# A change to a kernel

A Trainium2 kernel in raw Bass. Each change is traced through the code before it is run; then its result is given, and at the end why.

## The inputs

The reference program's inputs, by name, type and shape:

~~~text
x: float32 [4, 1024, 256]
ctx_768: float32 [4, 77, 192]
L0_attn_wq: float32 [256, 256]
L0_attn_wk: float32 [256, 256]
L0_attn_wv: float32 [256, 256]
L0_attn_wo: float32 [256, 256]
L0_xattn_Wq: float32 [256, 1024]
L0_xattn_Wk: float32 [192, 1024]
L0_xattn_Wv: float32 [192, 1024]
L0_xattn_Wo: float32 [1024, 256]
L0_xattn_bo: float32 [256]
L0_ffn_Wr: float32 [256, 8]
L0_ffn_br: float32 [8]
L0_ffn_W1: float32 [8, 256, 1024]
L0_ffn_b1: float32 [8, 1024]
L0_ffn_W2: float32 [8, 1024, 256]
L0_ffn_b2: float32 [8, 256]
~~~

## The kernel

This version passes the check below. Parts that the changes do not touch are left out, as marked.

~~~python
from contextlib import ExitStack
# ... lines 2 to 7 stand in the diff
ACT = mybir.ActivationFunctionType
AX = mybir.AxisListType.X
P = 128
EPS = 1e-5
NORM_MIN = 64.0
DENOM_MIN = 1e-6
def decoder_layer(nc, x, ctx_in, wq, wk, wv, wo, Wq, Wk, Wv, Wo, bo, Wr, br, W1, b1, W2, b2, out):
    B, N, C = x.shape
    H = 16
    D = C // H
    S = 32
    NK, CE = ctx_in.shape[1:]
    CEH = CE // 2
    INNER = Wq.shape[1]
    E, _, FF = W1.shape
    T = N // P
    CT = C // P
    G = H // 4
    QW = 512
    QH = N // QW
    QUADS = G * QH * T
    HP = H // 2
    FT = FF // P
    NKEY = H * NK
    PT = -(-NKEY // P)
    LAST = NKEY - (PT - 1) * P
    ctx = ExitStack()
    with ctx:
# ... lines 36 to 84 stand in the diff
        rstd = sb("rstd", [P, T])
# ... lines 86 to 93 stand in the diff
        xsum = sb("xsum", [P, CT])
        route_s = sb("route_s", [1, E])
        route_m = sb("route_m", [1, 8])
        route_i = sb("route_i", [1, 8], U32)
# ... lines 98 to 116 stand in the diff
            dve_step=1, batch_done=4,
# ... lines 118 to 126 stand in the diff
        def after(eng, name, n):
            assert 0 < n <= PER[name]
            eng.wait_ge(sem[name], n)
        def batch_end(eng):
# ... lines 131 to 140 stand in the diff
            for i, w in enumerate((wq, wk, wv)):
                sp.dma_start(w_nat[:, i], w.rearrange("(c p) i -> p c i", p=P)).then_inc(once["weights"], 16)
            sp.wait_ge(once["setup"], 1)
            for c in range(CT):
                for g in range(G):
                    sp.dma_start(wo_pad[:, c, g, :, 0:D], wo[c * P:(c + 1) * P, g * 4 * D:(g + 1) * 4 * D]
# ... lines 147 to 167 stand in the diff
                sp.dma_start(b1_rows[:, :], b1[bass.ds(e, 1)].rearrange("a (f p) -> (a f) p", p=P)).then_inc(sem["w_in"], 16)
                sp.dma_start(b2_sb[:, :], b2[bass.ds(e, 1)].to_broadcast([P, C])).then_inc(sem["w_in"], 16)
                sp.dma_start(W2_sb, W2[bass.ds(e, 1)].rearrange("a (f p) o -> p (a f) o", p=P)).then_inc(sem["w_in"], 16)
                for half in range(2):
                    t0 = half * T // 2
                    after(sp, "y_res", t0 + T // 2)
                    sp.dma_start(out[bass.ds(b, 1)].rearrange("a (t p) c -> p (a t) c", p=P)[:, t0:t0 + T // 2],
                                 x_res[:, t0:t0 + T // 2, :]).then_inc(sem["stored"], 16)
# ... lines 176 to 183 left out
        def _(pool):
            done = [0]
            def setup(ins):
                done[0] += 1
                ins.then_inc(once["setup"], 1)
                pool.wait_ge(once["setup"], done[0])
            setup(pool.memset(wo_pad, 0.0))
# ... lines 191 to 196 stand in the diff
                                     pattern=[[-S, 4], [0, S]], channel_multiplier=1))
# ... lines 198 to 215 stand in the diff
                for q in range(QUADS):
                    after(pool, "z_out", q + 1)
                    zt = root[:, q % NBUF, 2 * QW:4 * QW]
                    pool.tensor_tensor(zt, zt, zt, ALU.mult).then_inc(sem["z_sq"], 1)
                after(pool, "xhat", 2 * T)
                pool.tensor_tensor(x_res[:, :, :], x_res[:, :, :],
                                   bo_sb[:, None, :].to_broadcast([P, T, C]), ALU.add).then_inc(sem["bo_added"], 1)
# ... lines 223 to 228 left out
        def _(act):
# ... lines 230 to 233 left out
            for i in range(2):
                act.wait_ge(once["wtr"], 4 + i)
                act.activation(woT[:, 2 * i:2 * i + 2, :], PS[:, 3 + i, :].rearrange("p (g o) -> p g o", g=2),
                               ACT.Copy).then_inc(once["wtr_out"], 1)
            for i in range(4):
# ... lines 239 to 244 stand in the diff
                    act.activation(std[:, :], meanvar[:, :, 1], ACT.Sqrt, bias=EPS).then_inc(sem["std"], 1)
                def xT_out(i, t):
                    after(act, "tr", i * T + t + 1)
                    act.activation(xT[:, :, t * P:(t + 1) * P], PS[:, t % 2, 0:C].rearrange("p (c n) -> p c n", c=CT),
                                   ACT.Copy).then_inc(sem["xt"], 1)
                layer_norm_std(0)
                xT_out(0, 0)
                for t in range(T):
# ... lines 253 to 257 left out
                    src = PS[:, 2 + t % 2, :]
# ... lines 259 to 266 stand in the diff
                    after(act, "trq", f + 1)
                    act.activation(qT[:, g, half * 512:(half + 1) * 512], PS[:, f % 2, :], ACT.Copy
                                   ).then_inc(sem["q_ready"], 1)
# ... lines 270 to 281 left out
                for q in range(QUADS):
                    square(q)
# ... lines 284 to 305 stand in the diff
                def p_out(t, i):
                    n = min(4, PT - 4 * i)
                    after(act, "ptr", 3 * t + i + 1)
                    act.activation(pT[:, t % 2, 4 * i:4 * i + n, :],
                                   PS[:, 4 + (3 * t + i) % 2, 0:n * P].rearrange("p (i q) -> p i q", i=n), ACT.Copy
# ... lines 311 to 332 left out
                                   bias=b1_sb[:, f // 2:f // 2 + 1]).then_inc(sem["h_out"], 1)
# ... lines 334 to 339 stand in the diff
                    steps[0] += 1
                    ins.then_inc(sem["dve_step"], 1)
                    after(dve, "dve_step", steps[0])
                def tile_stats(src, t):
# ... lines 344 to 359 left out
                after(dve, "x_in", 16)
                for t in range(T - 1):
                    tile_stats(x_raw, t)
                step(tile_stats(x_raw, T - 1))
# ... lines 364 to 396 stand in the diff
                                      ).then_inc(sem["g_ready"], 1)
# ... lines 398 to 411 stand in the diff
                        after(dve, "pv", q - NBUF + 1)
# ... lines 413 to 430 stand in the diff
                                      ).then_inc(sem["o_res"], 1)
# ... lines 432 to 456 left out
                for t in range(T):
                    after(dve, "xsc", t + 1)
# ... lines 459 to 466 stand in the diff
                                      pmax[:, t % 2, :].rearrange("p (c h) -> p c h", c=4)[:, :, :, None]
                                      .to_broadcast([P, 4, 4, NK]), ALU.subtract).then_inc(sem["shifted"], 1)
# ... lines 469 to 487 left out
        def _(pe):
# ... lines 489 to 496 left out
            for i in range(2):
                for g in (2 * i, 2 * i + 1):
                    for o in range(CT):
                        last = pe.transpose(PS[:, 3 + i, (g % 2) * C + o * P:(g % 2) * C + (o + 1) * P],
                                            wo_pad[:, o, g].rearrange("p j s -> p (j s)"), ident[:, :])
                last.then_inc(once["wtr"], 1)
            for i in range(4):
                if i == 3:
                    pe.wait_ge(once["wtr_out"], 1)
                for h in (2 * i, 2 * i + 1):
                    for c in range(CT):
# ... lines 508 to 514 stand in the diff
                    if i * T + t >= 2:
                        after(pe, "xt", i * T + t - 1)
                    for c in range(CT):
                        last = pe.transpose(PS[:, t % 2, c * P:(c + 1) * P], x_hat[:, t, c * P:(c + 1) * P], ident[:, :])
                    last.then_inc(sem["tr"], 1)
                transpose_x(0, 0)
                for t in range(T):
# ... lines 522 to 532 left out
                    for c in range(CT):
                        last = pe.matmul(PS[:, 4 + t % 2, 0:C], xT[:, c, t * P:(t + 1) * P], wqkvT[:, c, 2 * C:3 * C],
                                         start=(c == 0), stop=(c == CT - 1))
                    last.then_inc(sem["v"], 1)
                after(pe, "nlow", 1)
                pe.transpose(PS[0:1, 6, 0:P], norm_low[:, :], ident[:, :]).then_inc(sem["nlowT"], 1)
                after(pe, "xt", T)
# ... lines 540 to 593 stand in the diff
                    for j in range(4):
                        mm = pe.matmul(acc[j * S:(j + 1) * S, :], v_aug[:, kt, 4 * g + j, :],
                                       root[:, q % NBUF, j * QW:(j + 1) * QW], start=False, stop=(kt == T - 1),
                                       skip_group_check=True)
                    mm.then_inc(sem["pv"], 1)
# ... lines 599 to 652 stand in the diff
                        after(pe, "o_res", t - 1)
                    for g in range(G):
# ... lines 655 to 661 stand in the diff
                def x_scores(t):
                    if t >= 1:
                        after(pe, "shifted", t)
# ... lines 665 to 671 stand in the diff
                    after(pe, "xnorm", t + 1)
                    for i in range(3):
                        if 3 * t + i >= 2:
                            after(pe, "pt_out", 3 * t + i - 1)
                        for k in range(4 * i, min(4 * i + 4, PT)):
                            n = P if k < PT - 1 else LAST
                            last = pe.transpose(PS[0:n, 4 + (3 * t + i) % 2, (k % 4) * P:(k % 4 + 1) * P],
                                                prob[:, t % 3, k * P:k * P + n], ident[:, :])
# ... lines 680 to 686 stand in the diff
                    for k in range(PT):
                        n = P if k < PT - 1 else LAST
                        last = pe.matmul(PS[:, 6 + t % 2, 0:C], pT[0:n, t % 2, k, :], Nb[0:n, k, :],
# ... lines 690 to 695 stand in the diff
# ... lines 696 to 741 left out
    for i, (shape, dtype) in enumerate(_OUTS):
# ... lines 743 to 747 left out
~~~

## The check

Each version is built for the chip and then run in the instruction-level simulator with its race detector on. The run must end, and the outputs must be finite and agree with the reference within bounds. A version can fail by a data race, a semaphore race, a deadlock, NaN or inf, wrong values, a read of memory that it has not written, or a refusal by the build. The simulator fills memory that was never written with NaN and refuses most reads of bytes that still belong to an earlier tile. The race detector takes semaphore waits and drains, with what follows from them, as order. Queue order serves between TensorE's matmuls and transposes, except in the row-tile case below; on another engine it does not order a compute instruction's write after an earlier compute instruction's read, whatever the distance. It also counts as data races, when nothing orders them, two engines on one PSUM bank and 32-partition quadrant, reads included; two matmuls from different row tiles of one tiling mode into one bank and quadrant; and two Pool instructions in which different Q7 cores both read or both write the same 16 partitions, the cores being counted from each operand's start partition. A wait on an engine's compute instruction covers its earlier compute instructions. Most reads of SBUF or PSUM bytes last written under another tensor's name are refused, padding included.

## Change 1, to the kernel above

~~~diff
--- before.py
+++ after.py
@@ -2,6 +2,7 @@
 import concourse.bass as bass
 from concourse import mybir
 F32 = mybir.dt.float32
+BF16 = mybir.dt.bfloat16
 I32 = mybir.dt.int32
 U32 = mybir.dt.uint32
 ALU = mybir.AluOpType
@@ -36,49 +37,61 @@
         def sb(name, shape, dt=F32):
             return ctx.enter_context(nc.sbuf_tensor(name, shape, dt))
         ident = sb("ident", [P, P])
+        ident16 = sb("ident16", [P, P], BF16)
         wqkvT = sb("wqkvT", [P, CT, 3 * C])
         woT = sb("woT", [P, G, C])
-        WqT = sb("WqT", [P, HP, C])
-        Wk_sb = sb("Wk_sb", [CEH, 2, INNER])
-        Wv_sb = sb("Wv_sb", [CEH, 2, INNER])
-        Wo_sb = sb("Wo_sb", [P, HP, C])
         Wr_sb = sb("Wr_sb", [P, CT, E])
         br_sb = sb("br_sb", [1, E])
         bo_sb = sb("bo_sb", [P, C])
         neg_block = sb("neg_block", [P, P])
         den_pick = sb("den_pick", [P, P])
-        row_mask = sb("row_mask", [P, 1])
         x_raw = sb("x_raw", [P, T, C])
         x_res = sb("x_res", [P, T, C])
         x_hat = sb("x_hat", [P, T, C])
         xT = sb("xT", [P, CT, N])
         arena_a = sb("arena_a", [P, T * 2 * H * S])
-        feat = arena_a[:, :].rearrange("p (t h s) -> p t h s", t=T, h=2 * H)
+        feat = arena_a[:, :].rearrange("p (w g t j s) -> p w g t j s", w=2, g=G, t=T, j=4)
         m_w = CT * NKEY
-        Mb = arena_a[:, 0:m_w].rearrange("p (c h k) -> p c h k", c=CT, h=H)
+        Mb = arena_a[:, 0:m_w].rearrange("p (c k) -> p c k", c=CT)
         Nb = arena_a[:, m_w:m_w + PT * C].rearrange("p (i o) -> p i o", i=PT)
         pT = arena_a[:, m_w + PT * C:m_w + PT * C + 2 * PT * P].rearrange("p (b i q) -> p b i q", b=2, i=PT)
         v_aug = sb("v_aug", [P, T, H, S])
+        NF, NS = D + 2, 6
+        KR = NS * NF
         arena_b = sb("arena_b", [P, 2 * G * N])
+        arena_s = sb("arena_s", [P, 7680])
         qT = arena_b[:, 0:G * N].rearrange("p (g n) -> p g n", g=G)
-        kT = arena_b[:, G * N:2 * G * N].rearrange("p (g n) -> p g n", g=G)
+        opT = (arena_b[:, G * N:2 * G * N].bitcast(BF16).rearrange("p (w j n) -> p w j n", w=2, j=4),
+               arena_s[:, 0:G * N].bitcast(BF16).rearrange("p (w j n) -> p w j n", w=2, j=4))
+        n_parts = 2 * T * 4 * KR // 2
+        parts = arena_s[:, G * N:G * N + n_parts].bitcast(BF16).rearrange(
+            "p (w x s f) -> p w x s f", w=2, x=T * 4, s=NS)
+        rest = sb("rest", [P, 2, T * 4, NF])
         hT = arena_b[:, :].rearrange("p (f n) -> p f n", f=FT)
         oT = sb("oT", [P, G, N])
         NBUF = 3
         arena_t = sb("arena_t", [P, NBUF * 4 * QW])
         root = arena_t[:, :].rearrange("p (b j q) -> p b (j q)", b=NBUF, j=4)
         sq = arena_t[:, 0:2 * 2 * C].rearrange("p (b c) -> p b c", b=2)
-        kx = arena_t[:, 0:HP * NK].rearrange("p (h k) -> p h k", h=HP)
-        vx = arena_t[:, HP * NK:2 * HP * NK].rearrange("p (h k) -> p h k", h=HP)
-        n_rows = arena_t[0:NK, 2 * HP * NK:2 * HP * NK + H * C].rearrange("p (h o) -> p h o", h=H)
+        Wq_nat = arena_a[:, 0:CT * INNER].rearrange("p (c i) -> p c i", c=CT)
+        Wk_sb = arena_a[0:CEH, 2048:4096].rearrange("p (c i) -> p c i", c=2)
+        Wv_sb = arena_a[0:CEH, 4096:6144].rearrange("p (c i) -> p c i", c=2)
+        Wo_sb = arena_a[:, 6144:8192].rearrange("p (h o) -> p h o", h=HP)
+        w_nat = arena_b[:, 0:3 * CT * C].rearrange("p (w c i) -> p w c i", w=3, c=CT)
+        wo_pad = arena_b[:, 2048:2048 + CT * G * P].rearrange("p (c g j s) -> p c g j s", c=CT, g=G, j=4)
+        WqT = arena_b[:, 4096:4096 + HP * C].rearrange("p (h c) -> p h c", h=HP)
+        ctxT = arena_b[0:CEH, 6144:6144 + 2 * B * NK].rearrange("p (c b k) -> p c b k", c=2, b=B)
+        ctx_sb = arena_b[0:NK, 3072:3072 + B * CE].rearrange("p (b c) -> p b c", b=B)
+        kx = arena_t[:, 0:HP * B * NK].rearrange("p (h b k) -> p h b k", h=HP, b=B)
+        vx = arena_t[:, HP * B * NK:2 * HP * B * NK].rearrange("p (h b k) -> p h b k", h=HP, b=B)
         prob = arena_t[:, 0:3 * NKEY].rearrange("p (b k) -> p b k", b=3)
         W1_sb = arena_t[:, 0:CT * FF].rearrange("p (c f) -> p c f", c=CT)
         W2_sb = arena_t[:, CT * FF:CT * FF + FT * C].rearrange("p (f o) -> p f o", f=FT)
         Gm = sb("Gm", [P, G, P])
-        norms = sb("norms", [P, T, 2 * H])
-        one_minus = sb("one_minus", [P, T, 2 * H])
-        inv = sb("inv", [P, T, 2 * H])
-        recip_den = sb("recip_den", [P, QW])
+        norms = sb("norms", [P, 2, G, T, 4])
+        one_minus = sb("one_minus", [P, 2, G, T, 4])
+        inv = sb("inv", [P, 2, G, T, 4])
+        recip_den = x_hat[:, 0:QW // C, :].rearrange("p t c -> p (t c)")
         stats = sb("stats", [P, T, 6])
         meanvar = sb("meanvar", [P, T, 2])
         std = sb("std", [P, T])
@@ -86,8 +99,6 @@
         norm_low = sb("norm_low", [P, 1])
         low1 = sb("low1", [1, 1])
         fast_flag = sb("fast_flag", [1, 1], I32)
-        ctx_sb = sb("ctx_sb", [NK, CE])
-        ctxT = sb("ctxT", [CEH, 2, NK])
         pmax = sb("pmax", [P, 2, H])
         psumr = sb("psumr", [P, 2, H])
         pinv = sb("pinv", [P, 2, H])
@@ -98,19 +109,25 @@
         b1_rows = sb("b1_rows", [FT, P])
         b1_sb = sb("b1_sb", [P, FT])
         b2_sb = sb("b2_sb", [P, C])
-        n_dram = nc.dram_tensor("n_rows_dram", (NKEY, C), F32, kind="Internal").ap()
+        n_dram = nc.dram_tensor("n_rows_dram", (B, NKEY, C), F32, kind="Internal").ap()
+        m_dram = nc.dram_tensor("m_cols_dram", (B, C, NKEY), F32, kind="Internal").ap()
+        n_stage = [oT[0:NK, :, :].rearrange("p g n -> p (g n)").rearrange("p (h o) -> p h o", h=H),
+                   arena_s[0:NK, 0:H * C].rearrange("p (h o) -> p h o", h=H)]
+        m_stage = arena_s[:, 0:B * NKEY].rearrange("p (b h k) -> p b h k", b=B, h=H)
+        SETS = (("n", 0, 0), ("m", 0, 1), ("n", 1, 0), ("m", 1, 1), ("n", 2, 0), ("n", 3, 1))
+        def stored_before(n, st):
+            return sum(which == st for _, _, which in SETS[:n])
         PS = ctx.enter_context(nc.psum_tensor("PS", [P, 8, 512], F32))
         PER = dict(
-            x_in=16, ctx_loaded=16, presets=4,
+            x_in=16, presets=4,
             stats=3, std=3, xhat=3 * T, tr=3 * T, xt=3 * T,
             qk=T, v=T, squares=T, qk_out=T, norm=T, v_out=T,
             nlow=1, nlowT=1, flag=1, scaled=2,
-            trq=2 * G, trk=2 * G, q_ready=2 * G, k_ready=2 * G, gmat=G, g_ready=G,
+            trq=2 * G, q_ready=2 * G, gmat=G, g_ready=G, split=G * 4, tr6=8 * G, op_ready=8 * G,
             sc_act=QUADS, sc_dve=QUADS, squared=QUADS, z_out=QUADS, z_sq=QUADS, rooted=QUADS, pv=QUADS,
-            acc_out=G * QH, den=G * QH, rden=G * QH, o_ready=G * QH,
+            acc_out=G * QH, den=G * QH, rden=2 * G * QH, o_ready=G * QH,
             oproj=T, o_res=T,
-            ctx_tr=1, ctx_t=1, kxp=2, vxp=2, kx_out=2, vx_out=2, mprod=8, m_out=8, nprod=HP, n_out=HP,
-            n_stored=16, n_in=32, bo_added=1,
+            mn_in=48, bo_added=1,
             xsc=T, xmax=T, shifted=T, xexp=T, xsum=T, xinv=T, xnorm=T, ptr=3 * T, pt_out=3 * T, xo=T, x_res=T,
             xs=1, rsc=1, route=1, w_in=64, b1_tr=1, b1_out=1, b2_added=1,
             h_prod=2 * FT, h_out=2 * FT, y=T, y_res=T, stored=32,
@@ -118,9 +135,9 @@
         )
         sem = {k: ctx.enter_context(nc.semaphore("s_" + k)) for k in PER}
         once = {k: ctx.enter_context(nc.semaphore("s_" + k)) for k in
-                ("weights", "setup", "wtr", "wtr_out")}
-        SETUP_STEPS = 17
-        PER["dve_step"] = 3 * (T + 2) + 3 + 6 + 3
+                ("weights", "setup", "wtr", "wtr_out", "kvx", "kvx_out", "mn", "m_out", "n_out", "stored0", "stored1")}
+        SETUP_STEPS = 13
+        PER["dve_step"] = 3 * (T + 2) + 3 + 6 + 3 + 5 * G
         go, gone = (ctx.enter_context(nc.semaphore("s_" + k)) for k in ("go", "gone"))
         first, last_sem = sem["x_in"].num, sem["batch_done"].num
         assert last_sem - first == len(sem) - 1
@@ -131,10 +148,7 @@
             eng.drain().then_inc(sem["batch_done"], 1)
             eng.wait_ge(go, 1)
             eng.sem_inc(gone, 1)
-        w_nat = arena_b[:, 0:4 * CT * C].rearrange("p (w c i) -> p w c i", w=4, c=CT)
-        wo_pad = arena_b[:, 4 * CT * C:4 * CT * C + CT * G * P].rearrange("p (c g j s) -> p c g j s", c=CT, g=G, j=4)
-        Wq_nat = arena_a[:, 0:CT * INNER].rearrange("p (c i) -> p c i", c=CT)
-        N_WEIGHT_DMAS = 3 + CT * G + 1 + 2 + 1 + 3
+        N_WEIGHT_DMAS = 3 + CT * G + 1 + 2 + 1 + 3 + 1
         block = ctx.enter_context(nc.Block())
         @block.sync
         def _(sp):
@@ -147,21 +161,35 @@
                                  .rearrange("p (j d) -> p j d", j=4)).then_inc(once["weights"], 16)
             sp.dma_start(Wq_nat, Wq.rearrange("(c p) i -> p c i", p=P)).then_inc(once["weights"], 16)
             for dst, w in ((Wk_sb, Wk), (Wv_sb, Wv)):
-                sp.dma_start(dst[:, :, :], w.rearrange("(c p) i -> p c i", p=CEH)).then_inc(once["weights"], 16)
-            sp.dma_start(Wo_sb[:, :, :], Wo.rearrange("(h p) o -> p h o", p=P)).then_inc(once["weights"], 16)
+                sp.dma_start(dst, w.rearrange("(c p) i -> p c i", p=CEH)).then_inc(once["weights"], 16)
+            sp.dma_start(Wo_sb, Wo.rearrange("(h p) o -> p h o", p=P)).then_inc(once["weights"], 16)
             sp.dma_start(Wr_sb[:, :, :], Wr.rearrange("(c p) e -> p c e", p=P)).then_inc(once["weights"], 16)
             sp.dma_start(br_sb[:, :], br.rearrange("(a e) -> a e", a=1)).then_inc(once["weights"], 16)
             sp.dma_start(bo_sb[:, :], bo.rearrange("(a c) -> a c", a=1).to_broadcast([P, C])).then_inc(once["weights"], 16)
+            sp.dma_start(ctx_sb, ctx_in.rearrange("b k c -> k b c")).then_inc(once["weights"], 16)
+            done_n, done_m = 0, 0
+            for kind, i, st in SETS:
+                if kind == "n":
+                    done_n += H // 2
+                    sp.wait_ge(once["n_out"], done_n)
+                    sp.dma_start(n_dram[i].rearrange("(h k) o -> k h o", h=H), n_stage[st]).then_inc(once[f"stored{st}"], 16)
+                else:
+                    done_m += H
+                    sp.wait_ge(once["m_out"], done_m)
+                    sp.dma_start(m_dram[:, i * P:(i + 1) * P, :].rearrange("b p k -> p b k"),
+                                 m_stage.rearrange("p b h k -> p b (h k)")).then_inc(once["stored1"], 16)
+            for st in range(2):
+                sp.wait_ge(once[f"stored{st}"], 16 * stored_before(len(SETS), st))
             with sp.Fori(0, B) as b:
                 sp.dma_start(x_raw[:, :, :], x[bass.ds(b, 1)].rearrange("a (t p) c -> p (a t) c", p=P)
                              ).then_inc(sem["x_in"], 16)
-                sp.dma_start(ctx_sb[:, :], ctx_in[bass.ds(b, 1)].rearrange("a k c -> (a k) c")).then_inc(sem["ctx_loaded"], 16)
-                after(sp, "n_out", HP)
-                sp.dma_start(n_dram.rearrange("(h k) o -> k h o", h=H), n_rows).then_inc(sem["n_stored"], 16)
-                after(sp, "n_stored", 16)
-                sp.dma_start(Nb[:, 0:PT - 1, :], n_dram[0:(PT - 1) * P, :].rearrange("(i p) o -> p i o", p=P)
-                             ).then_inc(sem["n_in"], 16)
-                sp.dma_start(Nb[0:LAST, PT - 1, :], n_dram[(PT - 1) * P:NKEY, :]).then_inc(sem["n_in"], 16)
+                after(sp, "split", 4 * G)
+                after(sp, "gmat", G)
+                sp.dma_start(Mb, m_dram[bass.ds(b, 1)].rearrange("a (c p) k -> p (a c) k", p=P)).then_inc(sem["mn_in"], 16)
+                sp.dma_start(Nb[:, 0:PT - 1, :], n_dram[bass.ds(b, 1), 0:(PT - 1) * P, :]
+                             .rearrange("a (i p) o -> p (a i) o", p=P)).then_inc(sem["mn_in"], 16)
+                sp.dma_start(Nb[0:LAST, PT - 1, :], n_dram[bass.ds(b, 1), (PT - 1) * P:NKEY, :]
+                             .rearrange("a p o -> (a p) o")).then_inc(sem["mn_in"], 16)
                 after(sp, "route", 1)
                 e = sp.value_load(route_i[0:1, 0:1], min_val=0, max_val=E - 1)
                 sp.dma_start(W1_sb, W1[bass.ds(e, 1)].rearrange("a (c p) f -> p (a c) f", p=P)).then_inc(sem["w_in"], 16)
@@ -191,6 +219,7 @@
             setup(pool.memset(ident[:, :], 0.0))
             setup(pool.affine_select(out=ident[:, :], in_=ident[:, :], compare_op=ALU.not_equal, fill=1.0,
                                      base=0, pattern=[[-1, P]], channel_multiplier=1))
+            setup(pool.tensor_copy(ident16[:, :], ident[:, :]))
             setup(pool.memset(den_pick[:, :], 0.0))
             pick = den_pick[:, :].rearrange("p (j m) -> p j m", j=4)
             setup(pool.affine_select(out=pick, in_=pick, compare_op=ALU.not_equal, fill=1.0, base=-D,
@@ -198,18 +227,16 @@
             setup(pool.memset(neg_block[:, :], 0.0))
             for j in range(4):
                 setup(pool.memset(neg_block[j * S:(j + 1) * S, j * S:(j + 1) * S], -1.0))
-            setup(pool.memset(row_mask[:, :], 1.0))
-            for j in range(4):
-                setup(pool.affine_select(out=row_mask[:, :], in_=row_mask[:, :], compare_op=ALU.not_equal, fill=0.0,
-                                         base=-(j * S + D + 2), pattern=[[0, 1]], channel_multiplier=1))
             setup(pool.memset(v_aug[:, :, :, D:S].rearrange("p t h s -> p (t h) s"), 0.0))
             setup(pool.memset(v_aug[:, :, :, D:D + 1].rearrange("p t h s -> p (t h) s"), 1.0))
             assert done[0] == SETUP_STEPS
-            pool.wait_ge(once["wtr_out"], 9)
+            pool.wait_ge(once["m_out"], 2 * H)
+            pool.wait_ge(once["n_out"], B * H // 2)
             with pool.Fori(0, B) as b:
-                presets = ((feat[:, :, :, D + 3:S].rearrange("p t h s -> p (t h) s"), 0.0),
-                           (feat[:, :, :, D + 2:D + 3].rearrange("p t h s -> p (t h) s"), 1.0),
-                           (feat[:, :, 0:H, D + 1:D + 2], 1.0), (feat[:, :, H:2 * H, D:D + 1], 2.0))
+                flat = feat.rearrange("p w g t j s -> p (w g t j) s")
+                half = flat.shape[1] // 2
+                presets = ((flat[:, :, D + 3:S], 0.0), (flat[:, :, D + 2:D + 3], 1.0),
+                           (flat[:, 0:half, D + 1:D + 2], 1.0), (flat[:, half:2 * half, D:D + 1], 2.0))
                 for i, (places, value) in enumerate(presets):
                     pool.memset(places, value).then_inc(sem["presets"], 1)
                     after(pool, "presets", i + 1)
@@ -239,6 +266,28 @@
                 act.wait_ge(once["wtr"], 6 + i)
                 act.activation(WqT[:, 2 * i:2 * i + 2, :], PS[:, (5 + i) % 8, :].rearrange("p (g o) -> p g o", g=2),
                                ACT.Copy).then_inc(once["wtr_out"], 1)
+            for c in range(2):
+                act.wait_ge(once["wtr"], 10 + c)
+                act.activation(ctxT[:, c], PS[0:CEH, 1 + c, 0:B * NK].rearrange("p (b k) -> p b k", b=B), ACT.Copy
+                               ).then_inc(once["wtr_out"], 1)
+            for i in range(2 * HP):
+                act.wait_ge(once["kvx"], i + 1)
+                act.activation((kx, vx)[i // HP][:, i % HP], PS[:, i % 4, 0:B * NK].rearrange("p (b k) -> p b k", b=B),
+                               ACT.Copy).then_inc(once["kvx_out"], 1)
+            at, stored = 0, 0
+            for n, (kind, i, st) in enumerate(SETS):
+                if kind == "m":
+                    at += H
+                    continue
+                if stored_before(n, st):
+                    act.wait_ge(once[f"stored{st}"], 16 * stored_before(n, st))
+                for k in range(H // 2):
+                    at += 1
+                    act.wait_ge(once["mn"], at)
+                    heads = 4 * (k // 2) + k % 2
+                    act.activation(n_stage[st][:, heads:heads + 3:2, :],
+                                   PS[0:NK, 4 + k % 4, :].rearrange("p (h o) -> p h o", h=2), ACT.Copy
+                                   ).then_inc(once["n_out"], 1)
             with act.Fori(0, B) as b:
                 def layer_norm_std(i):
                     after(act, "stats", i + 1)
@@ -259,8 +308,8 @@
                     act.activation(sq[:, t % 2, :], src, ACT.Square).then_inc(sem["squares"], 1)
                     if t == 0:
                         after(act, "presets", 4)
-                    act.activation(feat[:, t, 0:H, 0:D], src[:, 0:C].rearrange("p (h d) -> p h d", h=H), ACT.Copy)
-                    act.activation(feat[:, t, H:2 * H, 0:D], src[:, C:2 * C].rearrange("p (h d) -> p h d", h=H),
+                    act.activation(feat[:, 0, :, t, :, 0:D], src[:, 0:C].rearrange("p (g j d) -> p g j d", g=G, j=4), ACT.Copy)
+                    act.activation(feat[:, 1, :, t, :, 0:D], src[:, C:2 * C].rearrange("p (g j d) -> p g j d", g=G, j=4),
                                    ACT.Copy, scale=-4.0).then_inc(sem["qk_out"], 1)
                 for f in range(2 * G):
                     half, g = f // G, f % G
@@ -284,22 +333,6 @@
                     if q >= 1:
                         take_root(q - 1)
                 take_root(QUADS - 1)
-                after(act, "ctx_tr", 1)
-                act.activation(ctxT[:, :, :], PS[0:CEH, 0, 0:2 * NK].rearrange("p (c k) -> p c k", c=2), ACT.Copy
-                               ).then_inc(sem["ctx_t"], 1)
-                for i in range(2):
-                    after(act, "kxp", i + 1)
-                    act.activation(kx[:, 4 * i:4 * i + 4, :], PS[:, 1 + i, 0:4 * NK].rearrange("p (h k) -> p h k", h=4),
-                                   ACT.Copy).then_inc(sem["kx_out"], 1)
-                for i in range(2):
-                    after(act, "vxp", i + 1)
-                    act.activation(vx[:, 4 * i:4 * i + 4, :], PS[:, 3 + i, 0:4 * NK].rearrange("p (h k) -> p h k", h=4),
-                                   ACT.Copy).then_inc(sem["vx_out"], 1)
-                for i in range(HP):
-                    after(act, "nprod", i + 1)
-                    act.activation(n_rows[:, 4 * (i // 2) + i % 2:4 * (i // 2) + i % 2 + 3:2, :],
-                                   PS[0:NK, 2 * (i // 2 % 2) + i % 2, :].rearrange("p (h o) -> p h o", h=2), ACT.Copy
-                                   ).then_inc(sem["n_out"], 1)
                 layer_norm_std(1)
                 for t in range(T):
                     xT_out(1, t)
@@ -334,6 +367,18 @@
                 batch_end(act)
         @block.vector
         def _(dve):
+            at = 0
+            for n, (kind, i, st) in enumerate(SETS):
+                if kind == "n":
+                    at += H // 2
+                    continue
+                if stored_before(n, st):
+                    dve.wait_ge(once[f"stored{st}"], 16 * stored_before(n, st))
+                for k in range(H):
+                    at += 1
+                    dve.wait_ge(once["mn"], at)
+                    dve.tensor_scalar(m_stage[:, :, k, :], PS[:, k % 4, 0:B * NK].rearrange("p (b k) -> p b k", b=B),
+                                      float(INNER // H) ** -0.5, None, ALU.mult).then_inc(once["m_out"], 1)
             with dve.Fori(0, B) as b:
                 steps = [0]
                 def step(ins):
@@ -364,33 +409,67 @@
                 layer_norm(0, x_raw)
                 for t in range(T):
                     after(dve, "squares", t + 1)
-                    dve.tensor_reduce(norms[:, t, :], sq[:, t % 2, :].rearrange("p (h d) -> p h d", d=D), AX, ALU.add
+                    dve.tensor_reduce(norms[:, :, :, t, :].rearrange("p w g j -> p (w g) j"),
+                                      sq[:, t % 2, :].rearrange("p (h j d) -> p h j d", j=4, d=D), AX, ALU.add
                                       ).then_inc(sem["norm"], 1)
                     after(dve, "v", t + 1)
                     dve.tensor_copy(v_aug[:, t, :, 0:D], PS[:, 4 + t % 2, 0:C].rearrange("p (h d) -> p h d", h=H)
                                     ).then_inc(sem["v_out"], 1)
                 after(dve, "norm", T)
-                dve.tensor_reduce(norm_low[:, :], norms[:, :, :].rearrange("p t h -> p (t h)"), AX, ALU.min
+                norms_flat, om_flat, inv_flat = (a[:, :, :, :, :].rearrange("p w g t j -> p (w g t j)")
+                                                 for a in (norms, one_minus, inv))
+                half_n = T * H
+                flat = feat.rearrange("p w g t j s -> p (w g t j) s")
+                dve.tensor_reduce(norm_low[:, :], norms_flat, AX, ALU.min
                                   ).then_inc(sem["nlow"], 1)
-                step(dve.tensor_scalar(one_minus[:, :, :], norms[:, :, :], -1.0, 1.0, ALU.mult, ALU.add))
-                step(dve.reciprocal(inv[:, :, :], one_minus[:, :, :]))
+                step(dve.tensor_scalar(om_flat, norms_flat, -1.0, 1.0, ALU.mult, ALU.add))
+                step(dve.reciprocal(inv_flat, om_flat))
                 after(dve, "presets", 4)
-                dve.tensor_copy(feat[:, :, 0:H, D], norms[:, :, 0:H])
-                step(dve.tensor_scalar(feat[:, :, H:2 * H, D + 1], norms[:, :, H:2 * H], 2.0, None, ALU.mult))
+                dve.tensor_copy(flat[:, 0:half_n, D], norms_flat[:, 0:half_n])
+                step(dve.tensor_scalar(flat[:, half_n:2 * half_n, D + 1], norms_flat[:, half_n:2 * half_n], 2.0, None, ALU.mult))
                 after(dve, "nlowT", 1)
                 step(dve.tensor_reduce(low1[:, :], PS[0:1, 6, 0:P], AX, ALU.min))
                 dve.tensor_scalar(fast_flag[:, :], low1[:, :], NORM_MIN, None, ALU.is_ge).then_inc(sem["flag"], 1)
                 after(dve, "qk_out", T)
-                for half in range(2):
-                    part = feat[:, half * T // 2:(half + 1) * T // 2, :, 0:D + 2].rearrange("p t h s -> p (t h) s")
-                    r = inv[:, half * T // 2:(half + 1) * T // 2, :].rearrange("p t h -> p (t h)")
-                    dve.tensor_tensor(part, part, r[:, :, None].to_broadcast([P, T // 2 * 2 * H, D + 2]), ALU.mult
-                                      ).then_inc(sem["scaled"], 1)
-                for f in range(2 * G):
-                    half, g = f // G, f % G
-                    after(dve, "trk", f + 1)
-                    dve.tensor_scalar(kT[:, g, half * 512:(half + 1) * 512], PS[:, 2 + f % 2, :], row_mask[:, 0:1],
-                                      None, ALU.mult).then_inc(sem["k_ready"], 1)
+                for w in range(2):
+                    part = flat[:, w * half_n:(w + 1) * half_n, 0:NF]
+                    dve.tensor_tensor(part, part, inv_flat[:, w * half_n:(w + 1) * half_n, None]
+                                      .to_broadcast([P, half_n, NF]), ALU.mult).then_inc(sem["scaled"], 1)
+                after(dve, "scaled", 2)
+                def group(g):
+                    return feat[:, :, g, :, :, 0:NF].rearrange("p w t j s -> p w (t j) s")
+                def high_q(g):
+                    f = group(g)[:, 0]
+                    dve.tensor_copy(parts[:, 0, :, 0:4:3, :], f[:, :, None, :].to_broadcast([P, T * 4, 2, NF])
+                                    ).then_inc(sem["dve_step"], 1)
+                    dve.tensor_copy(parts[:, 0, :, 5, :], f).then_inc(sem["dve_step"], 1)
+                    steps[0] += 2
+                def high_k(g):
+                    f = group(g)[:, 1]
+                    step(dve.tensor_copy(parts[:, 1, :, 0:3, :], f[:, :, None, :].to_broadcast([P, T * 4, 3, NF])))
+                def less_high(g):
+                    step(dve.tensor_tensor(rest[:, :, :, :], group(g), parts[:, :, :, 0, :], ALU.subtract))
+                def middle(g):
+                    dve.tensor_copy(parts[:, 0, :, 1:5:3, :], rest[:, 0, :, None, :].to_broadcast([P, T * 4, 2, NF])
+                                    ).then_inc(sem["split"], 1)
+                    dve.tensor_copy(parts[:, 1, :, 3:5, :], rest[:, 1, :, None, :].to_broadcast([P, T * 4, 2, NF])
+                                    ).then_inc(sem["split"], 1)
+                    after(dve, "split", 4 * g + 2)
+                def low(g):
+                    for w, m, l in ((0, 1, 2), (1, 3, 5)):
+                        dve.tensor_tensor(parts[:, w, :, l, :], rest[:, w], parts[:, w, :, m, :], ALU.subtract
+                                          ).then_inc(sem["split"], 1)
+                def operand_out(g, e):
+                    after(dve, "tr6", 8 * g + e + 1)
+                    dve.tensor_copy(opT[g % 2][0:KR, e // 4, e % 4, :], PS[0:KR, 7, :].bitcast(BF16)
+                                    ).then_inc(sem["op_ready"], 1)
+                high_q(0)
+                high_k(0)
+                less_high(0)
+                middle(0)
+                low(0)
+                for e in range(8):
+                    operand_out(0, e)
                 for g in range(G):
                     after(dve, "gmat", g + 1)
                     dve.tensor_tensor(Gm[:, g, :], PS[:, 4 + g % 2, 0:P], neg_block[:, :], ALU.mult
@@ -398,14 +477,17 @@
                 def acc_out(i):
                     g, qh = i // QH, i % QH
                     after(dve, "pv", T * (i + 1))
-                    dve.tensor_copy(oT[:, g, qh * QW:(qh + 1) * QW], PS[:, 6 + i % 2, :]).then_inc(sem["acc_out"], 1)
+                    dve.tensor_copy(oT[:, g, qh * QW:(qh + 1) * QW], PS[:, 6, :]).then_inc(sem["acc_out"], 1)
+                def recip(i, part):
+                    if part == 0:
+                        after(dve, "den", i + 1)
+                    cols = slice(part * QW // 2, (part + 1) * QW // 2)
+                    dve.reciprocal(recip_den[:, cols], PS[:, 7, cols]).then_inc(sem["rden"], 1)
                 def normalise(i):
                     g, qh = i // QH, i % QH
-                    after(dve, "den", i + 1)
-                    dve.reciprocal(recip_den[:, :], PS[:, 6 + i % 2, :]).then_inc(sem["rden"], 1)
-                    after(dve, "rden", i + 1)
+                    after(dve, "rden", 2 * i + 2)
                     part = oT[:, g, qh * QW:(qh + 1) * QW]
-                    dve.tensor_tensor(part, part, recip_den[:, :], ALU.mult).then_inc(sem["o_ready"], 1)
+                    dve.tensor_tensor(part, part, recip_den, ALU.mult).then_inc(sem["o_ready"], 1)
                 for q in range(QUADS):
                     after(dve, "sc_dve", q + 1)
                     if q >= NBUF:
@@ -413,18 +495,29 @@
                     dve.tensor_scalar(root[:, q % NBUF, 2 * QW:4 * QW],
                                       PS[:, 4:6, :].rearrange("p j q -> p (j q)"), 0.0, 1.0, ALU.max, ALU.add
                                       ).then_inc(sem["z_out"], 1)
-                    if q >= T and q % T == 3:
+                    at, g = q % (QH * T), q // (QH * T)
+                    prev = g * QH - 2
+                    if q >= T and q % T == 1:
                         acc_out(q // T - 1)
-                    if q >= T and q % T == 5:
-                        normalise(q // T - 1)
-                acc_out(G * QH - 1)
-                normalise(G * QH - 1)
-                for i in range(8):
-                    c, odd, hh = i // 4, i // 2 % 2, i % 2
-                    after(dve, "mprod", i + 1)
-                    dve.tensor_scalar(Mb[:, c, 8 * hh + odd:8 * hh + odd + 7:2, :],
-                                      PS[:, i, 0:4 * NK].rearrange("p (h k) -> p h k", h=4),
-                                      float(INNER // H) ** -0.5, None, ALU.mult).then_inc(sem["m_out"], 1)
+                    if g:
+                        if at in (0, 1):
+                            recip(prev, at)
+                        if at in (3, 4):
+                            recip(prev + 1, at - 3)
+                        if at in (2, 5):
+                            normalise(prev + (at == 5))
+                    if g + 1 < G:
+                        for when, make in ((2, high_q), (5, high_k), (6, less_high), (7, middle), (7, low)):
+                            if at == when:
+                                make(g + 1)
+                        if at >= 8:
+                            operand_out(g + 1, at - 8)
+                for i in (G * QH - 2, G * QH - 1):
+                    if i % 2:
+                        acc_out(i)
+                    recip(i, 0)
+                    recip(i, 1)
+                    normalise(i)
                 for t in range(T):
                     after(dve, "oproj", t + 1)
                     dve.tensor_tensor(x_res[:, t, :], PS[:, 4 + t % 2, 0:C], x_raw[:, t, :], ALU.add
@@ -459,8 +552,6 @@
                     dve.tensor_reduce(pmax[:, t % 2, :].rearrange("p (c h) -> p c h", c=4), sc(t), AX, ALU.max
                                       ).then_inc(sem["xmax"], 1)
                     after(dve, "xmax", t + 1)
-                    if t == 0:
-                        after(dve, "n_stored", 16)
                     if t >= 3:
                         after(dve, "ptr", 3 * (t - 2))
                     dve.tensor_tensor(prob[:, t % 3, :].rearrange("p (c h k) -> p c h k", c=4, h=4), sc(t),
@@ -508,7 +599,47 @@
                         last = pe.transpose(PS[:, (5 + i) % 8, (h % 2) * C + c * P:(h % 2) * C + (c + 1) * P],
                                             Wq_nat[:, c, h * P:(h + 1) * P], ident[:, :])
                 last.then_inc(once["wtr"], 1)
-            pe.wait_ge(once["wtr_out"], 9)
+            pe.wait_ge(once["wtr_out"], 3)
+            for c in range(2):
+                for b in range(B):
+                    last = pe.transpose(PS[0:CEH, 1 + c, b * NK:(b + 1) * NK], ctx_sb[:, b, c * CEH:(c + 1) * CEH],
+                                        ident[0:NK, 0:NK])
+                last.then_inc(once["wtr"], 1)
+            pe.wait_ge(once["wtr_out"], 11)
+            for i in range(2 * HP):
+                if i >= 4:
+                    pe.wait_ge(once["kvx_out"], i - 3)
+                w, hp = (Wk_sb, Wv_sb)[i // HP], i % HP
+                for c in range(2):
+                    last = pe.matmul(PS[:, i % 4, 0:B * NK], w[:, c, hp * P:(hp + 1) * P],
+                                     ctxT[:, c].rearrange("p b k -> p (b k)"), start=(c == 0), stop=(c == 1))
+                last.then_inc(once["kvx"], 1)
+            pe.wait_ge(once["kvx_out"], 2 * HP)
+            n_done, m_done = 0, 0
+            for kind, i, st in SETS:
+                if kind == "n":
+                    for k in range(H // 2):
+                        if n_done >= 4:
+                            pe.wait_ge(once["n_out"], n_done - 3)
+                        odd = k % 2
+                        for h in range(2):
+                            hp = 2 * (k // 2) + h
+                            last = pe.matmul(PS[0:NK, 4 + k % 4, h * C:(h + 1) * C],
+                                             vx[64 * odd:64 * odd + 64, hp, i, :], Wo_sb[64 * odd:64 * odd + 64, hp, :],
+                                             start=True, stop=True)
+                        last.then_inc(once["mn"], 1)
+                        n_done += 1
+                else:
+                    for h in range(H):
+                        if m_done >= 4:
+                            pe.wait_ge(once["m_out"], m_done - 3)
+                        odd = h % 2
+                        pe.matmul(PS[:, h % 4, 0:B * NK], WqT[64 * odd:64 * odd + 64, h // 2, i * P:(i + 1) * P],
+                                  kx[64 * odd:64 * odd + 64, h // 2].rearrange("p b k -> p (b k)"),
+                                  start=True, stop=True).then_inc(once["mn"], 1)
+                        m_done += 1
+            pe.wait_ge(once["m_out"], 2 * H)
+            pe.wait_ge(once["n_out"], B * H // 2)
             with pe.Fori(0, B) as b:
                 def transpose_x(i, t):
                     after(pe, "xhat", i * T + t + 1)
@@ -540,54 +671,62 @@
                 after(pe, "qk_out", T)
                 for f in range(2 * G):
                     half, g = f // G, f % G
-                    if g == 0:
-                        after(pe, "scaled", half + 1)
+                    if f == 0:
+                        after(pe, "scaled", 1)
                     if f >= 2:
                         after(pe, "q_ready", f - 1)
                     for i in range(T // 2):
                         last = pe.transpose(PS[:, f % 2, i * P:(i + 1) * P],
-                                            feat[:, half * T // 2 + i, 4 * g:4 * g + 4, :].rearrange("p h s -> p (h s)"),
-                                            ident[:, :])
+                                            feat[:, 0, g, half * T // 2 + i].rearrange("p j s -> p (j s)"), ident[:, :])
                     last.then_inc(sem["trq"], 1)
-                    if f >= 2:
-                        after(pe, "k_ready", f - 1)
-                    for i in range(T // 2):
-                        last = pe.transpose(PS[:, 2 + f % 2, i * P:(i + 1) * P],
-                                            feat[:, half * T // 2 + i, H + 4 * g:H + 4 * g + 4, :]
-                                            .rearrange("p h s -> p (h s)"), ident[:, :])
-                    last.then_inc(sem["trk"], 1)
                 after(pe, "v_out", T)
+                after(pe, "scaled", 2)
                 for g in range(G):
                     if g >= 2:
                         after(pe, "g_ready", g - 1)
                     for t in range(T):
                         last = pe.matmul(PS[:, 4 + g % 2, 0:P],
-                                         feat[:, t, H + 4 * g:H + 4 * g + 4, :].rearrange("p h s -> p (h s)"),
+                                         feat[:, 1, g, t].rearrange("p j s -> p (j s)"),
                                          v_aug[:, t, 4 * g:4 * g + 4, :].rearrange("p h s -> p (h s)"),
                                          start=(t == 0), stop=(t == T - 1))
                     last.then_inc(sem["gmat"], 1)
+                def turn_operand(g, e):
+                    if e == 0:
+                        after(pe, "split", 4 * g + 4)
+                    if g or e:
+                        after(pe, "op_ready", 8 * g + e)
+                    if g > 1 and e == 0:
+                        after(pe, "rden", 4 * (g - 1))
+                    for t in range(T):
+                        last = pe.transpose(PS[0:KR, 7, :].bitcast(BF16)[:, t * P:(t + 1) * P],
+                                            parts[:, e // 4, 4 * t + e % 4].rearrange("p s f -> p (s f)"), ident16[:, :])
+                    last.then_inc(sem["tr6"], 1)
+                after(pe, "flag", 1)
+                for e in range(8):
+                    turn_operand(0, e)
                 after(pe, "q_ready", 2 * G)
-                after(pe, "k_ready", 2 * G)
                 after(pe, "g_ready", G)
                 def scores(q):
                     g, qh, kt = q // (QH * T), q // T % QH, q % T
                     if q >= 2:
                         after(pe, "squared", q - 1)
+                    if q % (QH * T) == 0:
+                        after(pe, "op_ready", 8 * (g + 1))
                     for j in range(4):
                         if j == 2 and q >= 1:
                             after(pe, "z_out", q)
                         bank = 2 * (q % 2) + j if j < 2 else 2 + j
-                        mm = pe.matmul(PS[:, bank, :], kT[j * S:(j + 1) * S, g, kt * P:(kt + 1) * P],
-                                       qT[j * S:(j + 1) * S, g, qh * QW:(qh + 1) * QW], start=True, stop=True)
+                        mm = pe.matmul(PS[:, bank, :], opT[g % 2][0:KR, 1, j, kt * P:(kt + 1) * P],
+                                       opT[g % 2][0:KR, 0, j, qh * QW:(qh + 1) * QW], start=True, stop=True)
                         if j % 2:
                             mm.then_inc(sem["sc_act" if j == 1 else "sc_dve"], 1)
                 def weigh(q):
                     g, qh, kt = q // (QH * T), q // T % QH, q % T
                     i = q // T
-                    acc = PS[:, 6 + i % 2, :]
+                    acc = PS[:, 6, :]
                     if kt == 0:
-                        if i >= 2:
-                            after(pe, "rden", i - 1)
+                        if i >= 1:
+                            after(pe, "acc_out", i)
                         pe.matmul(acc, Gm[:, g, :], qT[:, g, qh * QW:(qh + 1) * QW], start=True, stop=False,
                                   skip_group_check=True)
                     after(pe, "rooted", q + 1)
@@ -599,54 +738,25 @@
                 def denominators(i):
                     g, qh = i // QH, i % QH
                     after(pe, "acc_out", i + 1)
-                    pe.matmul(PS[:, 6 + i % 2, :], den_pick[:, :], oT[:, g, qh * QW:(qh + 1) * QW],
+                    if i:
+                        after(pe, "rden", 2 * i)
+                    after(pe, "op_ready", 8 * min(G, i // QH + 2))
+                    pe.matmul(PS[:, 7, :], den_pick[:, :], oT[:, g, qh * QW:(qh + 1) * QW],
                               start=True, stop=True).then_inc(sem["den"], 1)
                 for q in range(QUADS + 2):
                     if q < QUADS:
                         scores(q)
                     if q >= 2:
                         weigh(q - 2)
-                    if q > T and q % T == 4:
-                        denominators(q // T - 1)
+                    at, gq = q % (QH * T), q // (QH * T)
+                    if 0 < gq < G and at in (0, 3):
+                        denominators(gq * QH - 2 + (at == 3))
+                    if gq + 1 < G and at >= 8:
+                        turn_operand(gq + 1, at - 8)
+                denominators(G * QH - 2)
                 denominators(G * QH - 1)
                 after(pe, "squared", QUADS)
-                after(pe, "ctx_loaded", 16)
-                for c in range(2):
-                    last = pe.transpose(PS[0:CEH, 0, c * NK:(c + 1) * NK], ctx_sb[:, c * CEH:(c + 1) * CEH],
-                                        ident[0:NK, 0:NK])
-                last.then_inc(sem["ctx_tr"], 1)
-                after(pe, "ctx_t", 1)
                 after(pe, "z_out", QUADS)
-                for w, bank0, name in ((Wk_sb, 1, "kxp"), (Wv_sb, 3, "vxp")):
-                    for i in range(2):
-                        for h in range(4):
-                            for c in range(2):
-                                last = pe.matmul(PS[:, bank0 + i, h * NK:(h + 1) * NK],
-                                                 w[:, c, (4 * i + h) * P:(4 * i + h + 1) * P], ctxT[:, c, :],
-                                                 start=(c == 0), stop=(c == 1))
-                        last.then_inc(sem[name], 1)
-                after(pe, "kx_out", 2)
-                after(pe, "vx_out", 2)
-                after(pe, "rden", G * QH)
-                for i in range(8):
-                    c, odd, hh = i // 4, i // 2 % 2, i % 2
-                    for h in range(4):
-                        hp = 4 * hh + h
-                        last = pe.matmul(PS[:, i, h * NK:(h + 1) * NK],
-                                         WqT[64 * odd:64 * odd + 64, hp, c * P:(c + 1) * P],
-                                         kx[64 * odd:64 * odd + 64, hp, :], start=True, stop=True)
-                    last.then_inc(sem["mprod"], 1)
-                after(pe, "m_out", 8)
-                for i in range(HP):
-                    odd, bank = i % 2, 2 * (i // 2 % 2) + i % 2
-                    if i >= 4:
-                        after(pe, "n_out", i - 3)
-                    for h in range(2):
-                        hp = 2 * (i // 2) + h
-                        last = pe.matmul(PS[0:NK, bank, h * C:(h + 1) * C],
-                                         vx[64 * odd:64 * odd + 64, hp, :], Wo_sb[64 * odd:64 * odd + 64, hp, :],
-                                         start=True, stop=True)
-                    last.then_inc(sem["nprod"], 1)
                 after(pe, "o_ready", G * QH)
                 for t in range(T):
                     if t >= 2:
@@ -655,7 +765,6 @@
                         last = pe.matmul(PS[:, 4 + t % 2, 0:C], oT[:, g, t * P:(t + 1) * P], woT[:, g, :],
                                          start=(g == 0), stop=(g == G - 1))
                     last.then_inc(sem["oproj"], 1)
-                after(pe, "n_out", HP)
                 for t in range(T):
                     transpose_x(1, t)
                 after(pe, "xt", 2 * T)
@@ -665,7 +774,7 @@
                     for i in range(4):
                         for c in range(CT):
                             last = pe.matmul(PS[:, i, 0:4 * NK], xT[:, c, t * P:(t + 1) * P],
-                                             Mb[:, c, 4 * i:4 * i + 4, :].rearrange("p h k -> p (h k)"),
+                                             Mb[:, c, 4 * i * NK:4 * (i + 1) * NK],
                                              start=(c == 0), stop=(c == CT - 1))
                     last.then_inc(sem["xsc"], 1)
                 def x_turn(t):
@@ -680,7 +789,7 @@
                         last.then_inc(sem["ptr"], 1)
                 def x_weigh(t):
                     if t == 0:
-                        after(pe, "n_in", 32)
+                        after(pe, "mn_in", 48)
                     after(pe, "pt_out", 3 * t + 3)
                     if t >= 2:
                         after(pe, "x_res", t - 1)
@@ -690,6 +799,8 @@
                                          start=(k == 0), stop=(k == PT - 1))
                     last.then_inc(sem["xo"], 1)
                 after(pe, "o_res", T)
+                after(pe, "mn_in", 48)
+                after(pe, "o_ready", G * QH)
                 for t in range(T + 1):
                     if t < T:
                         x_scores(t)
~~~

### Trace

1. The diff, hunk by hunk.
- Names: BF16 is added. Standing buffers for Wk, Wv, Wo, WqT, ctx and recip_den become views of arena_a, arena_b, arena_t and x_hat. New are ident16, arena_s (opT[1], parts, m_stage, n_stage[1]) and rest. kT and row_mask go.
- Constants: H=16, so G=4; T=8 and, with QW=512, QH=2 follow from N=1024; D=16, NF=18, NS=6, KR=108.
- Semaphores: trk, k_ready and the ctx/kx/vx/m/n ones are gone; split, tr6, op_ready, mn_in and once kvx, kvx_out, mn, m_out, n_out, stored0/1 are new.
- SP: the staged N and M products go to DRAM before the loop, and Mb/Nb are loaded inside it.
- Pool: ident16 copy, row_mask removed, presets re-indexed.
- ACT: ctxT, kx/vx and n_stage copies before the loop.
- DVE: m_stage copies before the loop; bf16 splitting, operand_out in bank 7, acc_out in bank 6, recip in two halves.
- PE: pre-loop products; k transposes removed; turn_operand added; scores from opT; denominators in bank 7.

2. Is there space? The large buffers in bytes are: arenas a/b/s/t 32768+32768+30720+24576; x_raw, x_res, x_hat, xT 32768; v_aug 16384; oT 16384; wqkvT 6144; woT 4096; rest 4608; Gm 2048; three norm tensors 3072; ident, ident16, neg_block, den_pick 1792; bo and b2 2048. These make 210176. The small ones, listed in full, add about 1.5 KB, giving about 211.6 KB against about 212,800 bytes. The removed buffers (four of 8192, recip_den 2048, ctx_sb 768, ctxT about 616) exceed the added 35584, so the total falls. It fits.

3. Do the views fit? Taking NK=77, B=4 and CE=192 (the layouts fit: ctx_sb 3072..3840, WqT 4096..6144): m_stage 4928 ≤ 7680; opT[1] plus parts is 4096+3456=7552 ≤ 7680; kx and vx reach 4928 ≤ 6144; Mb, Nb and pT reach 7584 ≤ 8192.

4. Setup counts. Pool's calls are wo_pad, ident ×2, ident16, den_pick ×2, neg_block 1+4, v_aug 2: 13, equal to `SETUP_STEPS = 13`. Weight DMAs are 3+8+1+2+1+3+1=19, equal to `N_WEIGHT_DMAS`. The PE lines that wait for these are left out.

5. Can the staging order tangle? PE increments "mn" in SETS order; ACT counts n sets and skips 16 per m set, while DVE skips 8 per n set. For n1, ACT waits `stored0` ≥ 16, which SP meets after n_out ≥ 8. For m1, DVE waits stored1 ≥ 16, after m_out ≥ 16. For n3, ACT waits stored1 ≥ 32. PE at n_done=8 waits n_out ≥ 5, already met. All progress. Row tiles: odd=k%2 with bank 4+k%4 keeps each bank to one row half, and likewise h%4 for m. No conflict.

6. Entry to the loop: do old readers of the arenas finish first? SP waits 48 on stored0 and stored1 before x_in, and DVE waits x_in, so oT and arena_s are free. Pool and PE wait m_out 32 and n_out 32. That is closed.

7. Loop, PE side from the q transposes on. For f=0..7 PE transposes q into banks f%2, with q_ready from ACT. Then `after(pe, "v_out", T)` and `after(pe, "scaled", 2)`, and the G matrices:
`for g in range(G): if g >= 2: after(pe, "g_ready", g - 1)`, then eight matmuls into bank 4+g%2 and `last.then_inc(sem["gmat"], 1)`.
g=0: no wait, gmat=1. g=1: no wait, gmat=2. g=2: PE waits g_ready ≥ 1. g=3 would wait g_ready ≥ 2. Only after this loop come `after(pe, "flag", 1)` and `for e in range(8): turn_operand(0, e)`, whose `last.then_inc(sem["tr6"], 1)` gives the first tr6.

8. Loop, DVE side at the same place. After `after(dve, "scaled", 2)` the order is high_q(0), high_k(0), less_high(0), middle(0), low(0); split reaches 4. Next:
`for e in range(8): operand_out(0, e)`, where operand_out does `after(dve, "tr6", 8 * g + e + 1)`, so e=0 waits tr6 ≥ 1.
Only after those eight comes `for g in range(G): after(dve, "gmat", g + 1)` with the Gm product that does `.then_inc(sem["g_ready"], 1)`.

9. Question: can either wait be met from elsewhere? In the printed code g_ready is incremented only by the Gm product on DVE, and tr6 only by turn_operand on PE. Both are in-order queues: a PE wait at g=2 holds the later transposes, and a DVE wait at operand_out(0,0) holds the Gm products. The semaphores are cleared between batches, so no stale count helps. PE holds at g_ready ≥ 1 with gmat=2; DVE holds at tr6 ≥ 1 with g_ready=0. G=4, so g=2 is reached in the first batch. The old order had no such cycle: DVE's k_ready copies waited on trk, which PE issued before the gmat loop.

10. Are the earlier waits reachable, so this point is met? DVE needs presets 4 (Pool, after the loop entry), nlowT 1 (PE, before the q transposes), qk_out 8 (ACT); PE needs scaled and v_out (DVE, both earlier than operand_out). The ACT q copies wait trq only. All are satisfiable, so both engines arrive and stop. SP then waits split 16 and never sees it; it adds nothing.

11. Remaining places. recip_den is one buffer: normalise(0) reads it at q=18 (at=2), and recip(1,0) overwrites columns 0..255 at q=19 (at=3). Does anything order that write after the read? sc_dve 20 rests on z_out 19, which precedes normalise(0); den 2 rests on acc_out 2 (q=17) and rden 2, also earlier. dve_step is not waited on between. So a same-engine write after read stands unordered, a data race had the run reached q=19. Step 9 stops it in batch 0 before scores(0).

12. Bank 7 and operand legality. A bf16 transpose into the bitcast bank takes 1024 two-byte columns, 2 KiB, at unit step. As the Trainium skill's PSUM page states, a 2-byte transpose puts every element at its own address when runs are even and word-aligned; 8×128 columns are. DVE reads any dtype from PSUM. Splitting is q = h,m,l,h,m,h against k = h,h,h,m,m,l, which pairs correctly. No refusal shows.

13. Weighing. The cycle of step 9 is certain on every schedule and comes first; the unordered overwrite of step 11 lies behind it and is never reached. The forecast is a hang in the first batch: PE waiting for g_ready, DVE waiting for tr6.

Verdict before the run: it deadlocks (chance of passing: 2 in 100).

### Result

The version deadlocked.

~~~text
DeadlockException: Deadlock detected!
simulate(): machine quiescent with 66 timeline(s) still parked — deadlock:
  core 0 I-1230: parked on SemWait { wait: SyncWait { sync_type: semaphore, id: 122, ant_name: Some("s_tr6"), wait_mode: sem_ge_imm, wait_value: Some(1), wait_reg: None }, receive_overhead_ns: 7 }
  core 0 I-200: parked on SemWait { wait: SyncWait { sync_type: semaphore, id: 127, ant_name: Some("s_z_out"), wait_mode: sem_ge_imm, wait_value: Some(1), wait_reg: None }, receive_overhead_ns: 35 }
[cut]
~~~

## Trying a fix

Step 9 found this: I-1230, parked on s_tr6 ≥ 1, is DVE's `operand_out(0, 0)`; I-200 on s_z_out ≥ 1 is Pool, a follower; PE's g_ready wait is cut off. Reordering DVE suffices. Step 11's unordered `recip_den` overwrite is mended too.

~~~diff
--- before.py
+++ after.py
@@ -469,10 +469,10 @@
                 middle(0)
                 low(0)
-                for e in range(8):
-                    operand_out(0, e)
                 for g in range(G):
                     after(dve, "gmat", g + 1)
                     dve.tensor_tensor(Gm[:, g, :], PS[:, 4 + g % 2, 0:P], neg_block[:, :], ALU.mult
                                       ).then_inc(sem["g_ready"], 1)
+                for e in range(8):
+                    operand_out(0, e)
                 def acc_out(i):
                     g, qh = i // QH, i % QH
@@ -481,4 +481,6 @@
                 def recip(i, part):
                     if part == 0:
+                        if i:
+                            after(dve, "o_ready", i)
                         after(dve, "den", i + 1)
                     cols = slice(part * QW // 2, (part + 1) * QW // 2)
~~~

DVE now meets gmat 1 to 4 and gives g_ready before asking for tr6, so PE leaves its G loop and reaches `turn_operand(0, 0)`. The wait on o_ready i follows `normalise(i - 1)` in DVE's own order, so it cannot hang, and it orders the overwrite of `recip_den`. Counts and space stay as they were. The whole quad loop runs for the first time, so a hidden fault in it or in left-out lines is the main risk. Chance of passing: 79 in 100.

The patched version passed the check.

The pass confirms that the two repairs together suffice; neither was run alone, and the patched version was not run on a chip. The patch cures the cycle: DVE does the Gm products first, and the group-0 operand copies lose their place ahead of them. The wait on `o_ready` supplies the order that step 11 found missing at i=1 and that is missing in the same way at i=3 and 5; at other i, earlier waits already give it.

## Why change 1 failed

Two in-order queues that serve each other must take their exchanges in compatible order. The change put the tr6 exchange before the g_ready exchange on DVE and after it on PE. In the kernel before the change, DVE's work ahead of the Gm loop waited on `trk`, which PE issued before the matrix loop.

A chip would hang too: the Trainium skill's page on debugging hangs names unsatisfiable semaphore waits as a cause (not run).

The trace in hindsight. The forecast was right. Steps 7 to 9 decided it and hold. Step 1 has one slip: it lists arena_t among the new homes of the standing buffers, but Wk, Wv and Wo go to arena_a, WqT and ctx to arena_b and recip_den to x_hat; arena_t holds kx and vx, as it did before the change. Step 5's "already met" says more than the code gives: PE's last wait on n_out before it is for n_out ≥ 4, so PE may still wait there, but ACT's first eight copies need nothing further from PE, and its conclusion holds.

Step 4 named left-out PE lines. The patched version's pass settles that the build, the staging before the loop and the loop itself go through.

Step 11's second fault stands by the code: sc_dve 20, den 2, rden 2 and op_ready 16 all rest on DVE work before `normalise(0)` reads recip_den. The failing run never reached it, and the patched version carries the wait that orders it, so no run shows whether the detector reports it.

To carry over. When a change puts a new two-engine exchange beside an existing one, write both engines' waits and increments in program order and check that the two exchanges come in a compatible order, running the loop to the first trip that really waits (here g=2).
